# A change to a kernel

A Trainium2 kernel in raw Bass. Each change is traced through the code before it is run; then its result is given, and at the end why.

## The inputs

The reference program's inputs, by name, type and shape:

~~~text
L0_attn_x: float32 [2, 512, 256]
L0_attn_ln_gamma: float32 [256]
L0_attn_ln_beta: float32 [256]
L0_attn_expand: float32 [1088, 256]
L0_attn_project: float32 [256, 512]
L0_attn_pos_mult: float32 []
L0_ffn_router_w: float32 [32, 256]
L0_ffn_expert_bias: float32 [32]
L0_ffn_gate_w: float32 [32, 128, 256]
L0_ffn_up_w: float32 [32, 128, 256]
L0_ffn_down_w: float32 [32, 256, 128]
L0_ffn_shared_gate_w: float32 [128, 256]
L0_ffn_shared_up_w: float32 [128, 256]
L0_ffn_shared_down_w: float32 [256, 128]
~~~

## The kernel

This version passes the check below. Parts that the changes do not touch are left out, as marked.

~~~python
from contextlib import ExitStack
from itertools import islice
import concourse.bass as bass
from concourse import mybir
F32 = mybir.dt.float32
F16 = mybir.dt.float16
I32 = mybir.dt.int32
U32 = mybir.dt.uint32
ALU = mybir.AluOpType
ACT = mybir.ActivationFunctionType
AX = mybir.AxisListType.X
P = 128
B, S, D = 2, 512, 256
T = B * S // P
TB = S // P
DC = D // P
QK = D // 8
LOC = D
E, I, K = 32, 128, 4
EW = E + 1
SLOTS = 64
FAR = 1.0e30
EPS = 1e-5
ALPHA = 7.0
LN2 = 0.6931471805599453
AHEAD = 8
RING = 3
SQ_UP = 50
LN_EXP_SET = 6
UP = 64.0
WE = 2 * 2 * I + D
C_ID, C_LT, C_ONE, C_IOTA = 0, P, 2 * P, 3 * P
C_REL, C_MASK = 4 * P, 4 * P + S
C_TOK = C_MASK + S
C_PID = C_TOK + T
C_TRI = C_PID + 1
NCONST = C_TRI + 2 * E
X_QK, X_LIN, X_PRE, X_VAL = 0, 2 * QK, 2 * QK + LOC, 2 * QK + 2 * LOC
NEXP = 2 * QK + 4 * D
def attn_moe_program(nc, x, consts, small, rbias, expand, project, router, experts, out):
    x1_dram = nc.dram_tensor("x1_rows", [B * S, D], F32)
    y_dram = nc.dram_tensor("slot_rows", [SLOTS * P, D], F32)
    with ExitStack() as ctx:
        def sb(name, shape, dt=F32):
            return ctx.enter_context(nc.sbuf_tensor(name, shape, dt))
        def sem(name):
            return ctx.enter_context(nc.semaphore(name))
        bank = [ctx.enter_context(nc.psum_tensor(f"bank{n}", [P, 512], F32)) for n in range(8)]
        w_hi = sb("w_hi", [P, EW * WE], F16)
        w_lo = sb("w_lo", [P, EW * WE], F16)
        w_in = sb("w_in", [P, RING, WE])
        cst = sb("cst", [P, NCONST])
        sml = sb("sml", [P, 2 * DC + 1])
        bias_e = sb("bias_e", [P, E])
        ex_w = sb("ex_w", [P, DC, NEXP])
        pj_w = sb("pj_w", [P, 2 * DC, D])
        rt_w = sb("rt_w", [P, DC, E])
        x_sb = sb("x_sb", [P, T, D])
        z_sb = sb("z_sb", [P, T, D])
        x1 = z_sb
        hT = sb("hT", [P, DC, B * S])
        x1T = hT
        qT = sb("qT", [QK, B * S])
        kT = sb("kT", [QK, B * S])
        locT = sb("locT", [P, DC, B * S])
        val = sb("val", [P, T, D])
        gl = sb("gl", [P, 2, S])
        gv = sb("gv", [P, 2, D])
        bmat = sb("bmat", [P, S])
        s_sb = gl
        p_sb = sb("p_sb", [P, 2, S])
        pT = sb("pT", [P, S])
        aT = sb("aT", [P, 2, D])
        y1 = gv
# ... lines 75 to 79 left out
        pb = sb("pb", [P, 8])
        sc16 = sb("sc16", [P, 4 * P], F16)
        lg = sb("lg", [P, T, E])
        ra = sb("ra", [P, T, E])
# ... lines 84 to 89 left out
        topi = sb("topi", [P, T, 8], U32)
        topf = sb("topf", [P, T, K], F16)
        oh = sb("oh", [P, T, K, E], F16)
        prod = cst[:, C_REL:C_REL + T * K * E].rearrange("p (t k e) -> p t k e", t=T, k=K)
        pk = sb("pk", [P, T, K])
# ... lines 95 to 105 left out
        slot_t = sb("slot_t", [P, 2, T * K], I32)
        slot_r = sb("slot_r", [P, 2, T * K], F16)
        te_col = sb("te_col", [P, 1])
        te_row = sb("te_row", [1, SLOTS], I32)
        token = sb("token", [P, SLOTS], I32)
        ohr = ex_w[:, :, :].rearrange("p c n -> p (c n)")[:, 0:T * K * P // 2].bitcast(F16).rearrange("p (r n) -> p r n", n=T * K)
        idt = gl[:, :, :].rearrange("p a n -> p (a n)").bitcast(F16).rearrange("p (s n) -> p s n", n=T * K)
        xg = val
        y_sb = hT[:, 0, :].rearrange("p (a n) -> p a n", a=4)
        xT = hT[:, 1, :].bitcast(F16).rearrange("p (a n) -> p a n", a=4)
        work = x_sb[:, :, :].rearrange("p t d -> p (t d)")
        def ring(at, count, width):
            return work[:, at:at + count * width].rearrange("p (a n) -> p a n", a=count)
        gu, sg, hh = ring(0, 2, 2 * I), ring(4 * I, 2, I), ring(6 * I, 2, I)
        hTs = work[:, 8 * I:8 * I + 4 * P].bitcast(F16).rearrange("p (a n) -> p a n", a=4)
        shared = locT[:, :, :].rearrange("p c (t d) -> p (c t) d", d=D)
        yg = w_hi[:, 0:2 * T * K * D].bitcast(F32).rearrange("p (j d) -> p j d", d=D)
        acc = s_sb[:, :, 0:D]
        fin = p_sb[:, :, 0:D]
        ident = cst[:, C_ID:C_ID + P]
        before16 = sc16[:, P:2 * P]
        ones16 = sc16[:, 2 * P:3 * P]
# ... lines 128 to 169 left out
        r_act = sem("r_act")
        oh_ready = sem("oh_ready")
        pos_done = sem("pos_done")
        ntcol_ready = sem("ntcol_ready")
        start_done = sem("start_done")
        te_ready = sem("te_ready")
        ter_done = sem("ter_done")
        te_loaded = sem("te_loaded")
        slotr_ready = sem("slotr_ready")
        counted = sem("counted")
        tile1h_ready = sem("tile1h_ready")
        idt_ready = sem("idt_ready")
        ohr_ready = sem("ohr_ready")
        list_done = sem("list_done")
        token_ready = sem("token_ready")
        slots_ready = sem("slots_ready")
        gath = [sem(f"gath{n}") for n in range(AHEAD)]
        xt_done = sem("xt_done")
        xth_ready = sem("xth_ready")
        xt_ready = sem("xt_ready")
        gu_done = sem("gu_done")
        clipped = sem("clipped")
        silu_ready = sem("silu_ready")
        hh_ready = sem("hh_ready")
        hth_ready = sem("hth_ready")
        ht_ready = sem("ht_ready")
        dn_done = sem("dn_done")
        y_ready = sem("y_ready")
        y_stored = [sem(f"y_stored{n}") for n in range(4)]
        yg_in = [sem(f"yg_in{t}") for t in range(T - 1)]
        yg_last = [sem(f"yg_last{k}") for k in range(K)]
        shared_ready = sem("shared_ready")
        tail = sem("tail")
        var3_ready = sem("var3_ready")
        norm_ready = sem("norm_ready")
        rstd3_ready = sem("rstd3_ready")
        fin_ready = sem("fin_ready")
        out_stored = [sem(f"out_stored{n}") for n in range(2)]
        block = ctx.enter_context(nc.Block())
        JOBS = 5 + TB
        def released(n):
            b, j = divmod(n, JOBS)
            if j == 0:
                return qk_ready, 2 * b + 2
            if j in (1, 3):
                return gelu_ready, 6 * b + (j + 1) // 2
            return geglu_ready, 6 * b + (j // 2 if j < 5 else j - 2)
        def last_released(bank_no):
            return released(max(n for n in range(2 * JOBS) if 4 + n % 4 == bank_no))
        x_rows = x.rearrange("b (t p) d -> p (b t) d", p=P)
        out_rows = out.rearrange("b (t p) d -> p (b t) d", p=P)
        x1_rows = x1_dram.ap().rearrange("(t p) d -> t p d", p=P)
        y_rows = y_dram.ap()
        SLOT_RUN, SHARED_RUN = range(SLOTS), range(SLOTS, SLOTS + T)
        def among(tile, run):
            return not isinstance(tile, int) or tile in run
        def turn(t):
            b, i = divmod(t, TB)
            if b == B - 1:
                i = TB - 1 - i
            return b * TB + i, b, i
        LAG_PT, LAG_AV, LAG_PJ, LAG_FIN, LAG_XT, LAG_LG = 1, 2, 3, 4, 5, 6
        @block.sync
        def _(sp):
            sp.dma_start(x_sb[:, 0:TB, :], x_rows[:, 0:TB, :]).then_inc(ld_x[0], 16)
            sp.dma_start(cst[:, 0:P], consts[:, 0:P]).then_inc(ld_id, 16)
            sp.dma_start(sml[:, :], small).then_inc(ld_s, 16)
            sp.dma_start(ex_w[:, :, 0:X_VAL], expand[:, :, 0:X_VAL]).then_inc(ld_ex, 16)
            sp.dma_start(x_sb[:, TB:T, :], x_rows[:, TB:T, :]).then_inc(ld_x[1], 16)
            sp.dma_start(ex_w[:, :, X_VAL:NEXP], expand[:, :, X_VAL:NEXP]).then_inc(ld_val, 16)
            sp.dma_start(cst[:, P:NCONST], consts[:, P:NCONST]).then_inc(ld_c, 16)
            sp.dma_start(bias_e[:, :], rbias.to_broadcast([P, E])).then_inc(ld_b, 16)
            sp.dma_start(pj_w[:, :, :], project).then_inc(ld_pj, 16)
            sp.dma_start(rt_w[:, :, :], router).then_inc(ld_pj, 16)
            for e in range(RING):
                sp.dma_start(w_in[:, e, :], experts[:, e, :]).then_inc(ld_w[e], 16)
            with sp.Fori(1, EW // RING) as n:
                for j in range(RING):
                    sp.wait_ge(wlo_ready, RING * n + (j - RING + 1))
                    sp.dma_start(w_in[:, j, :], experts[:, bass.ds(RING * n + j, 1), :].rearrange("p o w -> p (o w)")).then_inc(ld_w[j], 16)
            for t in range(T):
                sp.wait_ge(x1_ready, t + 1)
                tile = turn(t)[0]
                sp.dma_start(x1_rows[tile], x1[:, tile, :]).then_inc(x1_stored, 16)
            with sp.Fori(0, SLOTS // 4) as n:
                for j in range(4):
                    sp.wait_ge(y_ready, 4 * n + (j + 1))
                    sp.dma_start(y_rows[bass.ds(n * (4 * P) + j * P, P), :], y_sb[:, j, :]).then_inc(y_stored[j], 16)
            for t in range(T):
                sp.wait_ge(fin_ready, t + 1)
# ... lines 260 to 263 left out
        def _(pool):
# ... lines 265 to 271 left out
            for m in range(SLOTS):
                if m >= AHEAD:
                    pool.wait_ge(xt_done, m - AHEAD + 1)
                pool.indirect_dma_start(
                    xg[:, m % AHEAD, :], None, x1_dram.ap(),
                    bass.IndirectOffsetOnAxis(ap=token[:, m:m + 1], axis=0)).then_inc(gath[m % AHEAD], 16)
            pool.wait_ge(slots_ready, 1)
            for j in range(4):
                pool.wait_ge(y_stored[j], 16 * SLOTS // 4)
            for t in range(T):
                for k in range(K):
                    n = t * K + k
                    pool.indirect_dma_start(
                        yg[:, n, :], None, y_rows,
                        bass.IndirectOffsetOnAxis(ap=slot_i[:, n:n + 1], axis=0)).then_inc(yg_in[t] if t < T - 1 else yg_last[k], 16)
        @block.tensor
        def _(pe):
            def turn_z(b):
                for c in range(DC):
                    for i in range(TB):
                        t = b * TB + i
                        pe.wait_ge(z_ready, t + 1)
                        mm = pe.transpose(bank[2 * b + c][:, i * P:(i + 1) * P],
                                          z_sb[:, t, c * P:(c + 1) * P], ident)
                    mm.then_inc(zt_done, 1)
            def expand_mm(n, rows, parts, lhs, rhs):
                if n >= 4:
                    pe.wait_ge(*released(n - 4))
                for c in range(DC):
                    mm = pe.matmul(bank[4 + n % 4][0:parts, 0:rows], lhs(c), rhs(c),
                                   start=(c == 0), stop=(c == DC - 1))
                mm.then_inc(ex_done, 1)
            pe.wait_ge(ld_id, 16)
            turn_z(0)
            for b in range(B):
# ... lines 307 to 310 left out
                for j, (at, width) in enumerate([(X_QK, 2 * QK), (X_PRE, P), (X_LIN, P),
                                                 (X_PRE + P, P), (X_LIN + P, P)]):
                    expand_mm(n + j, S, width, lambda c: ex_w[:, c, at:at + width], lambda c: hT[:, c, toks])
                if b == 0:
                    turn_z(1)
                pe.wait_ge(ld_val, 16)
                for i in range(TB):
                    t = b * TB + i
                    expand_mm(n + 5 + i, 2 * D, P, lambda c: hT[:, c, t * P:(t + 1) * P],
                              lambda c: ex_w[:, c, X_VAL:X_VAL + 2 * D])
            def scores(t):
                tile, b, i = turn(t)
                pe.wait_ge(qk_ready, 2 * (b + 1))
                if t >= 2:
                    pe.wait_ge(smax_ready, t - 1)
                pe.matmul(bank[t % 2][:, 0:(i + 1) * P], qT[:, tile * P:(tile + 1) * P],
                          kT[:, b * S:b * S + (i + 1) * P], start=True, stop=True).then_inc(sc_done, 1)
            def turn_probs(t):
                pe.wait_ge(p_ready, t + 1)
                if t >= 1:
                    pe.wait_ge(pt_ready, t)
                for j in range(turn(t)[2] + 1):
                    mm = pe.transpose(bank[2][:, j * P:(j + 1) * P], p_sb[:, t % 2, j * P:(j + 1) * P], ident)
                mm.then_inc(pt_done, 1)
            def attend(t):
                tile, b, i = turn(t)
                pe.wait_ge(pt_ready, t + 1)
                pe.wait_ge(geglu_ready, 6 * b + 3 + i)
                if t == 0:
                    pe.wait_ge(*last_released(4))
                else:
                    pe.wait_ge(at_ready, t)
                for v in range(2):
                    for j in range(i + 1):
                        mm = pe.matmul(bank[4][:, v * P:(v + 1) * P], val[:, b * TB + j, v * P:(v + 1) * P],
                                       pT[:, j * P:(j + 1) * P], start=(j == 0), stop=(j == i))
                mm.then_inc(av_done, 1)
            def project_mm(t):
                tile, b, i = turn(t)
                pe.wait_ge(at_ready, t + 1)
                pe.wait_ge(ld_pj, 32)
                if t == 0:
                    pe.wait_ge(*last_released(5))
                else:
                    pe.wait_ge(y1_ready, t)
                for c in range(2 * DC):
                    lhs = locT[:, c, tile * P:(tile + 1) * P] if c < DC else aT[:, t % 2, (c - DC) * P:(c - DC + 1) * P]
                    mm = pe.matmul(bank[5][:, 0:D], lhs, pj_w[:, c, :], start=(c == 0), stop=(c == 2 * DC - 1))
                mm.then_inc(pj_done, 1)
            def turn_x1(t):
                pe.wait_ge(x1_ready, t + 1)
                if t == 0:
                    pe.wait_ge(*last_released(6))
                else:
                    pe.wait_ge(x1t_ready, t)
                for c in range(DC):
                    mm = pe.transpose(bank[6][:, c * P:(c + 1) * P], x1[:, turn(t)[0], c * P:(c + 1) * P], ident)
                mm.then_inc(x1t_done, 1)
            def logits(t):
                tile, b, i = turn(t)
                pe.wait_ge(x1t_ready, t + 1)
                if t == 0:
                    pe.wait_ge(*last_released(7))
                for c in range(DC):
                    mm = pe.matmul(bank[7 if b else 3][:, i * E:(i + 1) * E], x1T[:, c, tile * P:(tile + 1) * P],
                                   rt_w[:, c, :], start=(c == 0), stop=(c == DC - 1))
                mm.then_inc(lg_done, 1)
            for s in range(T + LAG_LG):
                for lag, stage in ((0, scores), (LAG_LG, logits), (LAG_XT, turn_x1), (LAG_PJ, project_mm),
                                   (LAG_AV, attend), (LAG_PT, turn_probs)):
                    if 0 <= s - lag < T:
                        stage(s - lag)
            XT, GU, DN = (2, 7), (3, 4), (0, 1, 5, 6)
            def turn_rows(m, j, arrived):
                if isinstance(m, int) and m >= SLOTS:
                    rows = x1[:, m - SLOTS, :]
                else:
                    pe.wait_ge(gath[j % AHEAD], arrived)
                    rows = xg[:, j % AHEAD, :]
                for c in range(DC):
                    mm = pe.transpose(bank[XT[j % 2]][:, c * P:(c + 1) * P], rows[:, c * P:(c + 1) * P], ident)
                mm.then_inc(xt_done, 1)
            def three(dst, lefts, rights):
                n = len(lefts)
                for c in range(n):
                    for a_, b_ in ((0, 0), (0, 1), (1, 0)):
                        mm = pe.matmul(dst, lefts[c][a_], rights[c][b_], start=(c == 0 and a_ + b_ == 0),
                                       stop=(c == n - 1 and a_ == 1))
                return mm
            def gate_up_mm(m, j, w):
                pe.wait_ge(xt_ready, m + 1)
                xs = [[xT[:, j % 4, (part * DC + c) * P:(part * DC + c + 1) * P] for part in range(2)] for c in range(DC)]
                for side in range(2):
                    mm = three(bank[GU[j % 2]][:, side * I:side * I + P], w[side], xs)
                mm.then_inc(gu_done, 1)
            def down_mm(m, j, w):
                pe.wait_ge(ht_ready, m + 1)
                three(bank[DN[j % 4]][:, 0:D], [[hTs[:, j % 4, part * P:(part + 1) * P] for part in range(2)]],
                      w[2]).then_inc(dn_done, 1)
            def rank_mm(half):
                pe.wait_ge(oh_ready, half + 1)
                if half == 0:
                    pe.wait_ge(smax_ready, T - 1)
                for t in range(half * TB, (half + 1) * TB):
                    for k in range(K):
                        first = t == 0 and k == 0
                        n = T - t
                        rhs = oh[:, t, k, :].unsqueeze(1).to_broadcast([P, n, E])
                        pe.matmul(bank[0][:, (t + 1) * E:(T + 1) * E], ones16, rhs,
                                  start=first, stop=False, skip_group_check=True)
                        mm = pe.matmul(bank[0][:, t * E:(t + 1) * E], before16, oh[:, t, k, :],
                                       start=False, stop=(t == T - 1 and k == K - 1), skip_group_check=True)
                if half == 1:
                    mm.then_inc(pos_done, 1)
            def starts_mm():
                pe.wait_ge(ntcol_ready, 1)
                pe.wait_ge(smax_ready, T)
                pe.matmul(bank[1][:, 0:2 * E], ntcol[:, :].to_broadcast([E, P]), cst[0:E, C_TRI:C_TRI + 2 * E],
                          start=True, stop=True).then_inc(start_done, 1)
            def tile_experts_mm():
                pe.wait_ge(te_ready, 1)
                pe.matmul(bank[1][0:1, 0:P], te_col[:, :], ident, start=True, stop=True).then_inc(ter_done, 1)
            def token_list_mm():
                pe.wait_ge(ohr_ready, 1)
                for n in range(T * K):
                    if n % K == 0:
                        pe.wait_ge(idt_ready, n // K + 1)
                    mm = pe.matmul(bank[0][:, 0:SLOTS], ohr[:, :, n], idt[:, :, n],
                                   start=(n == 0), stop=(n == T * K - 1))
                mm.then_inc(list_done, 1)
            rank_mm(0)
            rank_mm(1)
            starts_mm()
            tile_experts_mm()
            token_list_mm()
            pe.wait_ge(te_loaded, 1)
            pe.wait_ge(wlo_ready, EW)
            pe.wait_ge(at_ready, T)
            pe.wait_ge(r_dve, 6)
            pe.wait_ge(token_ready, 1)
            def parts_at(e):
                def columns(at, width):
                    return [w[:, bass.ds(e + at, width)] for w in (w_hi, w_lo)]
                return [[columns(c * 2 * I + side * I, I) for c in range(DC)] for side in range(2)] + [[columns(DC * 2 * I, D)]]
            def weights_of(first, m, back, count):
                _, es = nc.values_load_multi_w_load_instructions(
                    te_row[0:1, bass.ds(m - back, back + count)], engines=[mybir.EngineType.PE],
                    min_val=0, max_val=(E - 1) * WE,
                    skip_runtime_bounds_check_because="the experts' numbers were bounded where they were counted")
                return {first - back + i: parts_at(e) for i, e in enumerate(es)}
            def step(m, j, run, weights, arrived):
                if among(m, run):
                    gate_up_mm(m, j, weights[j])
                if among(m + 2, run):
                    turn_rows(m + 2, j + 2, arrived[(j + 2) // AHEAD])
                if among(m - 4, run):
                    down_mm(m - 4, j, weights[j - 4])
            turn_rows(0, 0, 16)
            turn_rows(1, 1, 16)
            ws = weights_of(0, 0, 0, AHEAD)
            for m in range(AHEAD):
                step(m, m, SLOT_RUN, ws, [16, 32])
            with pe.Fori(1, SLOTS // AHEAD - 1) as n:
                ws = weights_of(0, AHEAD * n, 4, AHEAD)
                arrived = [pe.snap(16 * n + 16), pe.snap(16 * n + 32)]
                for j in range(AHEAD):
                    step(AHEAD * n + j, j, SLOT_RUN, ws, arrived)
            ws = weights_of(SLOTS - AHEAD, SLOTS - AHEAD, 4, AHEAD)
            for m in range(SLOTS - AHEAD, SLOTS + 4):
                step(m, m, SLOT_RUN, ws, {(m + 2) // AHEAD: 16 * SLOTS // AHEAD})
            turn_rows(SLOTS, SLOTS, None)
            turn_rows(SLOTS + 1, SLOTS + 1, None)
            ws = {m: parts_at(E * WE) for m in SHARED_RUN}
            for m in range(SLOTS, SLOTS + T + 4):
                step(m, m, SHARED_RUN, ws, {(m + 2) // AHEAD: None})
        @block.vector
        def _(dve):
            steps = [0]
            def mark(ins):
                steps[0] += 1
                ins.then_inc(vec, 1)
                return steps[0]
            def link(ins):
                dve.wait_ge(vec, mark(ins))
            def polish(cols):
                v, r, a, c = mv[:, cols, 1:2], rs[:, cols].unsqueeze(2), nt[:, cols, 0:1], nt[:, cols, 1:2]
                link(dve.scalar_tensor_tensor(out=a, in0=v, scalar=EPS, in1=r, op0=ALU.add, op1=ALU.mult))
                link(dve.scalar_tensor_tensor(out=c, in0=a, scalar=-0.5, in1=r, op0=ALU.mult, op1=ALU.mult))
                link(dve.scalar_tensor_tensor(out=r, in0=c, scalar=1.5, in1=r, op0=ALU.add, op1=ALU.mult))
            def split_lo(e):
                dve.wait_ge(whi_ready, e + 1)
                cols = slice(e * WE, (e + 1) * WE)
                dve.scalar_tensor_tensor(out=w_lo[:, cols], in0=w_in[:, e % RING, :], scalar=UP, in1=w_hi[:, cols],
                                         op0=ALU.mult, op1=ALU.subtract).then_inc(wlo_ready, 1)
            for b in range(B):
# ... lines 506 to 524 left out
            link(dve.scalar_tensor_tensor(out=bmat[:, :], in0=cst[:, C_REL:C_REL + S], scalar=pb[:, 3:4],
                                          in1=cst[:, C_MASK:C_MASK + S], op0=ALU.mult, op1=ALU.add))
            experts_left = iter(range(EW))
            for b in range(B):
                for _ in range(2):
# ... lines 530 to 584 left out
            def half(h):
                ts = slice(h * TB, (h + 1) * TB)
                return [b[:, ts, :] for b in (lg, ra, re_, rb, rc, score, sel)]
            def logits_out(h):
                l = half(h)[0]
                dve.wait_ge(lg_done, (h + 1) * TB)
                dve.tensor_copy(l, bank[7 if h else 3][:, 0:TB * E].rearrange("p (t e) -> p t e", e=E)).then_inc(r_dve, 1)
            def one_plus(h):
                l, a, e, u, d, q, c = half(h)
                dve.wait_ge(r_act, 3 * h + 1)
                dve.tensor_scalar(u, e, 1.0, None, ALU.add).then_inc(r_dve, 1)
                dve.wait_ge(r_dve, 3 * h + 2)
                link(dve.scalar_tensor_tensor(out=d, in0=u, scalar=-1.0, in1=e, op0=ALU.add, op1=ALU.subtract))
            def softplus(h):
                l, a, e, u, d, q, c = half(h)
                dve.wait_ge(r_act, 3 * h + 2)
                link(dve.scalar_tensor_tensor(out=a, in0=l, scalar=0.0, in1=a, op0=ALU.max, op1=ALU.add))
                link(dve.tensor_tensor(a, a, d, ALU.subtract))
                dve.tensor_scalar(a, a, 2.0 ** -110, None, ALU.max).then_inc(r_dve, 1)
            def root(h):
                l, a, e, u, d, q, c = half(h)
                dve.wait_ge(r_dve, 3 * h + 3)
                dve.wait_ge(r_act, 3 * h + 3)
                link(dve.tensor_tensor(e, a, u, ALU.mult))
                link(dve.scalar_tensor_tensor(out=d, in0=e, scalar=-0.5, in1=u, op0=ALU.mult, op1=ALU.mult))
                link(dve.scalar_tensor_tensor(out=q, in0=d, scalar=1.5, in1=e, op0=ALU.add, op1=ALU.mult))
            def greatest(h):
                l, a, e, u, d, q, c = half(h)
                link(dve.tensor_tensor(c, q, bias_e[:, :].unsqueeze(1).to_broadcast([P, TB, E]), ALU.add))
                for t in range(h * TB, (h + 1) * TB):
                    ins = dve.max(top[:, t, :], sel[:, t, :])
                link(ins)
            def one_hots(h):
                ts = slice(h * TB, (h + 1) * TB)
                for t in range(h * TB, (h + 1) * TB):
                    ins = dve.max_index(topi[:, t, :], top[:, t, :], sel[:, t, :])
                link(ins)
                link(dve.tensor_copy(topf[:, ts, :], topi[:, ts, 0:K]))
                dve.tensor_tensor(oh[:, ts, :, :],
                                  iota16[:, 0:E].unsqueeze(1).unsqueeze(1).to_broadcast([P, TB, K, E]),
                                  topf[:, ts, :].unsqueeze(3).to_broadcast([P, TB, K, E]),
                                  ALU.is_equal).then_inc(oh_ready, 1)
            def chosen_scores(h):
                ts = slice(h * TB, (h + 1) * TB)
                dve.wait_ge(oh_ready, h + 1)
                link(dve.tensor_tensor(prod[:, ts, :, :], oh[:, ts, :, :],
                                       score[:, ts, :].unsqueeze(2).to_broadcast([P, TB, K, E]), ALU.mult))
                link(dve.tensor_reduce(pk[:, ts, :], prod[:, ts, :, :], AX, ALU.add))
            def shares():
                link(dve.tensor_reduce(psum_k[:, :, 0:1], pk[:, :, :], AX, ALU.add))
                link(dve.tensor_scalar(psum_k[:, :, 0:1], psum_k[:, :, 0:1], 1e-20, None, ALU.add))
                link(dve.reciprocal(psum_k[:, :, 1:2], psum_k[:, :, 0:1]))
                link(dve.tensor_tensor(pk[:, :, :], pk[:, :, :], psum_k[:, :, 1:2].to_broadcast([P, T, K]), ALU.mult))
            def count_tiles():
                dve.wait_ge(pos_done, 1)
                link(dve.tensor_scalar(ntile_i[:, :], bank[0][:, T * E:(T + 1) * E], float(P - 1), None, ALU.add))
                link(dve.tensor_scalar(ntile_j[:, :], ntile_i[:, :], 7, None, ALU.logical_shift_right))
                link(dve.tensor_copy(ntile[:, :], ntile_j[:, :]))
                dve.tensor_tensor_reduce(ntd[:, :], ntile[0:E, :], ident[0:E, 0:E], 1.0, 0.0, ALU.mult, ALU.add,
                                         ntcol[:, :]).then_inc(ntcol_ready, 1)
            def tile_experts():
                dve.wait_ge(start_done, 1)
                dve.tensor_scalar(base[:, :], bank[1][:, 0:E], float(P), None, ALU.mult)
                link(dve.tensor_copy(ends[:, :], bank[1][:, E:2 * E]))
                link(dve.tensor_scalar(ends[:, :], ends[:, :], cst[:, C_PID:C_PID + 1], None, ALU.is_le, ALU.add,
                                       accum_out=te_col[:, :]))
                dve.tensor_scalar(te_col[:, :], te_col[:, :], float(E - 1), None, ALU.min).then_inc(te_ready, 1)
            def find_slots():
                link(dve.tensor_tensor(posb[:, :, :], bank[0][:, 0:T * E].rearrange("p (t e) -> p t e", e=E),
                                       base[:, :].unsqueeze(1).to_broadcast([P, T, E]), ALU.add))
                link(dve.tensor_tensor(prod[:, :, :, :], oh[:, :, :, :],
                                       posb[:, :, :].unsqueeze(2).to_broadcast([P, T, K, E]), ALU.mult))
                link(dve.tensor_reduce(slot_f[:, :].rearrange("p (t k) -> p t k", k=K), prod[:, :, :, :], AX, ALU.add))
                link(dve.tensor_copy(slot_i[:, :], slot_f[:, :]))
                dve.tensor_scalar(slot_t[:, 0, :], slot_i[:, :], 7, None, ALU.logical_shift_right)
                link(dve.tensor_scalar(slot_t[:, 1, :], slot_i[:, :], P - 1, None, ALU.bitwise_and))
                dve.tensor_copy(slot_r[:, :, :], slot_t[:, :, :]).then_inc(slotr_ready, 1)
                dve.wait_ge(slotr_ready, 1)
            def expert_rows():
                dve.wait_ge(ter_done, 1)
                dve.tensor_scalar(te_row[:, :], bank[1][0:1, 0:SLOTS], float(WE), None, ALU.mult).then_inc(te_loaded, 1)
            def list_operands():
                dve.wait_ge(counted, 2)
                dve.tensor_tensor(idt[:, :, :], idt[:, :, :],
                                  slot_r[:, 0, :].unsqueeze(1).to_broadcast([P, SLOTS, T * K]), ALU.is_equal).then_inc(tile1h_ready, 1)
                dve.tensor_tensor(ohr[:, :, :], ohr[:, :, :],
                                  slot_r[:, 1, :].unsqueeze(1).to_broadcast([P, P, T * K]), ALU.is_equal).then_inc(ohr_ready, 1)
            def token_list():
                dve.wait_ge(list_done, 1)
                dve.tensor_copy(token[:, :], bank[0][:, 0:SLOTS]).then_inc(token_ready, 1)
            def low_xT(m, j):
                dve.wait_ge(xth_ready, m + 1)
                dve.tensor_tensor(xT[:, j % 4, D:2 * D], bank[(2, 7)[j % 2]][:, 0:D], xT[:, j % 4, 0:D],
                                  ALU.subtract).then_inc(xt_ready, 1)
            def clip(m, j):
                dve.wait_ge(gu_done, m + 1)
                dve.tensor_scalar(gu[:, j % 2, :], bank[(3, 4)[j % 2]][:, 0:2 * I], ALPHA * UP, -ALPHA * UP,
                                  ALU.min, ALU.max).then_inc(clipped, 1)
            def low_hT(m, j):
                dve.wait_ge(hth_ready, m + 1)
                dve.tensor_tensor(hTs[:, j % 4, P:2 * P], hh[:, j % 2, :], hTs[:, j % 4, 0:P],
                                  ALU.subtract).then_inc(ht_ready, 1)
            def gate_times_up(m, j):
                dve.wait_ge(silu_ready, m + 1)
                dve.tensor_tensor(hh[:, j % 2, :], sg[:, j % 2, :], gu[:, j % 2, I:2 * I], ALU.mult).then_inc(hh_ready, 1)
            for s in range(T + LAG_LG):
                attention_step(s)
                if s == TB + LAG_LG:
                    one_plus(0)
                for e in islice(experts_left, min(s, 2)):
                    split_lo(e)
                if s == TB + LAG_LG - 1:
                    logits_out(0)
                if s == TB + LAG_LG:
                    softplus(0)
                if s == TB + LAG_LG + 1:
                    root(0)
            dve.wait_ge(consts_ready, 1)
            dve.wait_ge(ld_b, 16)
            greatest(0)
            logits_out(1)
            one_hots(0)
            one_plus(1)
            softplus(1)
            root(1)
            greatest(1)
            one_hots(1)
            chosen_scores(1)
            count_tiles()
            tile_experts()
            find_slots()
            expert_rows()
            list_operands()
            token_list()
            chosen_scores(0)
            shares()
            dve.drain().then_inc(slots_ready, 1)
            def shared_rows(m):
                dve.wait_ge(dn_done, m + 1)
                dve.scalar_tensor_tensor(out=shared[:, m - SLOTS, :], in0=bank[(0, 1, 5, 6)[m % 4]][:, 0:D], scalar=1.0 / (UP * UP),
                                         in1=x1[:, m - SLOTS, :], op0=ALU.mult, op1=ALU.add).then_inc(shared_ready, 1)
            def step(m, j, run):
                if run == SHARED_RUN and among(m - 5, run):
                    shared_rows(m - 5)
                if among(m - 1, run):
                    gate_times_up(m - 1, j + 3)
                if among(m - 2, run):
                    low_hT(m - 2, j + 2)
                if among(m, run):
                    clip(m, j)
                if among(m + 2, run):
                    low_xT(m + 2, j + 2)
            low_xT(0, 0)
            low_xT(1, 1)
            for m in range(4):
                step(m, m, SLOT_RUN)
            with dve.Fori(1, SLOTS // 4 - 1) as n:
                for j in range(4):
                    step(4 * n + j, j, SLOT_RUN)
            for m in range(SLOTS - 4, SLOTS + 2):
                step(m, m, SLOT_RUN)
            low_xT(SLOTS, SLOTS)
            low_xT(SLOTS + 1, SLOTS + 1)
            for m in range(SLOTS, SLOTS + T + 5):
                step(m, m, SHARED_RUN)
            dve.wait_ge(shared_ready, T)
            done = [0]
            def mark(ins):
                ins.then_inc(tail, 1)
                done[0] += 1
                return done[0]
            def add_expert(t, k, before):
                a = acc[:, t % 2, :]
                if t == T - 1:
                    dve.wait_ge(yg_last[k], 16)
                elif k == 0:
                    dve.wait_ge(yg_in[t], 16 * K)
                if k == 0 and t >= 2:
                    dve.wait_ge(fin_ready, t - 1)
                if k > 0:
                    dve.wait_ge(tail, before)
                return mark(dve.scalar_tensor_tensor(
                    out=a, in0=yg[:, t * K + k, :], scalar=pk[:, t, k:k + 1],
                    in1=shared[:, t, :] if k == 0 else a, op0=ALU.mult, op1=ALU.add))
            def polish_part(t, i, before):
                v, r, a, c = mv[:, t, 1:2], rs[:, t:t + 1], nt[:, t, 0:1], nt[:, t, 1:2]
                if i == 0:
                    dve.wait_ge(rstd3_ready, t + 1)
                    return mark(dve.scalar_tensor_tensor(out=a, in0=v, scalar=EPS, in1=r, op0=ALU.add, op1=ALU.mult))
                dve.wait_ge(tail, before)
                if i == 1:
                    return mark(dve.scalar_tensor_tensor(out=c, in0=a, scalar=-0.5, in1=r, op0=ALU.mult, op1=ALU.mult))
                if i == 2:
                    return mark(dve.scalar_tensor_tensor(out=r, in0=c, scalar=1.5, in1=r, op0=ALU.add, op1=ALU.mult))
                dve.scalar_tensor_tensor(out=a, in0=mv[:, t, 0:1], scalar=-1.0, in1=r,
                                         op0=ALU.mult, op1=ALU.mult).then_inc(norm_ready, 1)
# ... lines 781 to 792 left out
        def _(act):
            steps = [0]
            def link(ins):
                steps[0] += 1
                ins.then_inc(act_, 1)
                act.wait_ge(act_, steps[0])
            def rstd(cols, ready):
                r = rs[:, cols].unsqueeze(2)
                act.activation(r, mv[:, cols, 1:2], ACT.Ln, bias=EPS).then_inc(act_, 1)
                steps[0] += 1
                act.wait_ge(act_, steps[0])
                act.activation(r, r, ACT.Exp, scale=-0.5).then_inc(ready, 1)
            def load_ln_exp():
                act.add_instruction(mybir.InstLoadActFuncSet(
                    act_func_set_id=LN_EXP_SET, name=nc.get_next_instruction_name(), engine=mybir.EngineType.Activation))
            def split_hi(e):
                act.wait_ge(ld_w[e % RING], 16 * (e // RING + 1))
                act.activation(w_hi[:, e * WE:(e + 1) * WE], w_in[:, e % RING, :], ACT.Copy, scale=UP).then_inc(whi_ready, 1)
            def copy_hT(b):
                for c in range(DC):
                    act.wait_ge(zt_done, b * DC + c + 1)
                    act.activation(hT[:, c, b * S:(b + 1) * S], bank[2 * b + c][:, :], ACT.Identity,
                                   bias=sml[:, DC + c:DC + c + 1], scale=sml[:, c:c + 1]).then_inc(h_ready, 1)
            load_ln_exp()
            act.wait_ge(var_ready, 1)
# ... lines 818 to 826 left out
            for b in range(B):
                n = b * JOBS
                cols = slice(b * S, (b + 1) * S)
                act.wait_ge(ex_done, n + 1)
                act.activation(qT[:, cols], bank[4 + n % 4][0:QK, :], ACT.Copy, scale=-float(QK) ** -0.5).then_inc(qk_ready, 1)
                act.activation(kT[:, cols], bank[4 + n % 4][QK:2 * QK, :], ACT.Copy).then_inc(qk_ready, 1)
                split_hi(next(experts_left))
                split_hi(next(experts_left))
# ... lines 835 to 851 left out
            def exps(t):
                tile, b, i = turn(t)
                w = (i + 1) * P
                act.wait_ge(smax_ready, t + 1)
                if t >= 2:
                    act.wait_ge(pt_done, t - 1)
                act.activation(p_sb[:, t % 2, 0:w], s_sb[:, t % 2, 0:w], ACT.Exp, bias=mxs[:, tile, 0:1], scale=-1.0,
                               accum_out=mxs[:, tile, 1:2]).then_inc(exp_ready, 1)
            def copy_pT(t):
                tile, b, i = turn(t)
                w = (i + 1) * P
                act.wait_ge(pt_done, t + 1)
                if t >= 1:
                    act.wait_ge(av_done, t)
                act.activation(pT[:, 0:w], bank[2][:, 0:w], ACT.Copy).then_inc(pt_ready, 1)
            def copy_aT(t):
                act.wait_ge(av_done, t + 1)
                if t >= 2:
                    act.wait_ge(pj_done, t - 1)
                act.activation(aT[:, t % 2, :], bank[4][:, 0:D], ACT.Copy).then_inc(at_ready, 1)
            def rstd2(t):
                act.wait_ge(y1_ready, t + 1)
                tile = turn(t)[0]
                rstd(slice(tile, tile + 1), rstd2_ready)
            def copy_x1T(t):
                tile = turn(t)[0]
                act.wait_ge(x1t_done, t + 1)
                act.wait_ge(ex_done, 2 * JOBS)
                act.activation(x1T[:, :, tile * P:(tile + 1) * P], bank[6][:, 0:D].rearrange("p (c n) -> p c n", c=DC),
                               ACT.Copy).then_inc(x1t_ready, 1)
            def exp_of_logits(h):
                ts = slice(h * TB, (h + 1) * TB)
                act.wait_ge(r_dve, 3 * h + 1)
                link(act.activation(ra[:, ts, :], lg[:, ts, :], ACT.Abs))
                act.activation(re_[:, ts, :], ra[:, ts, :], ACT.Exp, scale=-1.0).then_inc(r_act, 1)
            def ln_of_sum(h):
                ts = slice(h * TB, (h + 1) * TB)
                act.wait_ge(r_dve, 3 * h + 2)
                act.activation(ra[:, ts, :], rb[:, ts, :], ACT.Ln).then_inc(r_act, 1)
            def inverse_root(h):
                ts = slice(h * TB, (h + 1) * TB)
                act.wait_ge(r_dve, 3 * h + 3)
                link(act.activation(rb[:, ts, :], ra[:, ts, :], ACT.Ln, scale=2.0 ** SQ_UP))
                act.activation(rb[:, ts, :], rb[:, ts, :], ACT.Exp, scale=-0.5, bias=0.5 * SQ_UP * LN2).then_inc(r_act, 1)
            for s in range(T + LAG_LG):
                for lag, stage in ((LAG_XT, copy_x1T), (None, split_hi), (LAG_AV, copy_aT), (LAG_PJ, rstd2),
                                   (LAG_PT, copy_pT), (0, exps), (None, split_hi)):
                    if lag is None:
                        for e in islice(experts_left, int(s >= 1)):
                            stage(e)
                    elif 0 <= s - lag < T:
                        stage(s - lag)
                if s == TB + LAG_LG - 1:
                    exp_of_logits(0)
                if s == TB + LAG_LG:
                    ln_of_sum(0)
                if s == TB + LAG_LG + 1:
                    inverse_root(0)
            exp_of_logits(1)
            ln_of_sum(1)
            inverse_root(1)
            act.wait_ge(tile1h_ready, 1)
            for t in range(T):
                part = idt[:, :, t * K:(t + 1) * K]
                act.activation(part, part, ACT.Copy, scale=cst[:, C_TOK + t:C_TOK + t + 1]).then_inc(idt_ready, 1)
            def high_xT(m, j):
                act.wait_ge(xt_done, m + 1)
                act.activation(xT[:, j % 4, 0:D], bank[(2, 7)[j % 2]][:, 0:D], ACT.Copy).then_inc(xth_ready, 1)
            def silu(m, j):
                act.wait_ge(clipped, m + 1)
                act.activation(sg[:, j % 2, :], gu[:, j % 2, 0:I], ACT.Silu, scale=1.0 / UP).then_inc(silu_ready, 1)
            def high_hT(m, j):
                act.wait_ge(hh_ready, m + 1)
                act.activation(hTs[:, j % 4, 0:P], hh[:, j % 2, :], ACT.Copy).then_inc(hth_ready, 1)
            def copy_y(m, j):
                if not (isinstance(m, int) and m < 4):
                    act.wait_ge(y_stored[j % 4], 16 * (m // 4) if isinstance(m, int) else 4 * m - 4 * (j % 4))
                act.wait_ge(dn_done, m + 1)
                act.activation(y_sb[:, j % 4, :], bank[(0, 1, 5, 6)[j % 4]][:, 0:D], ACT.Copy, scale=1.0 / (UP * UP)).then_inc(y_ready, 1)
            def step(m, j, run):
                if run == SLOT_RUN and among(m - 5, run):
                    copy_y(m - 5, j + 3)
                if among(m - 1, run):
                    silu(m - 1, j + 3)
                if among(m - 2, run):
                    high_hT(m - 2, j + 2)
                if among(m + 2, run):
                    high_xT(m + 2, j + 2)
            high_xT(0, 0)
            high_xT(1, 1)
            for m in range(12):
                step(m, m, SLOT_RUN)
            with act.Fori(3, SLOTS // 4 - 1) as n:
                for j in range(4):
                    step(4 * n + j, j, SLOT_RUN)
            for m in range(SLOTS - 4, SLOTS + 5):
                step(m, m, SLOT_RUN)
            high_xT(SLOTS, SLOTS)
            high_xT(SLOTS + 1, SLOTS + 1)
            for m in range(SLOTS, SLOTS + T + 2):
                step(m, m, SHARED_RUN)
            load_ln_exp()
            def finish(t):
                act.wait_ge(norm_ready, t + 1)
                if t >= 2:
                    act.wait_ge(out_stored[t % 2], 16 * (t // 2))
                act.activation(fin[:, t % 2, :], acc[:, t % 2, :], ACT.Identity,
                               bias=nt[:, t, 0:1], scale=rs[:, t:t + 1]).then_inc(fin_ready, 1)
            for t in range(T + 1):
                if t >= 1:
# ... lines 962 to 965 left out
def _constants(np):
# ... lines 967 to 980 left out
    c[:, C_TRI + E:C_TRI + 2 * E] = p <= e
    return c
def kernel(**inputs):
    import numpy as np
    import concourse.bacc as bacc
    from concourse.bass_utils import run_bass_kernel_spmd as run
    a = {k: np.asarray(v) for k, v in inputs.items()}
    def chunked(w, lead):
        return w.T.reshape(lead, P, w.shape[0]).transpose(1, 0, 2)
    ex = a["L0_attn_expand"]
    loc, value = 2 * QK, 2 * QK + LOC
    pre = 2 * QK + 2 * D
    ex = np.concatenate([ex[0:2 * QK], ex[loc:loc + D], ex[pre:pre + D], ex[value:value + D], ex[pre + D:pre + 2 * D]])
    gate = np.concatenate([a["L0_ffn_gate_w"], a["L0_ffn_shared_gate_w"][None]])
    up = np.concatenate([a["L0_ffn_up_w"], a["L0_ffn_shared_up_w"][None]])
    dn = np.concatenate([a["L0_ffn_down_w"], a["L0_ffn_shared_down_w"][None]])
    gu = np.concatenate([gate, up], axis=1)
    gu = gu.transpose(2, 0, 1).reshape(DC, P, EW, 2 * I).transpose(1, 2, 0, 3).reshape(P, EW, 2 * 2 * I)
    small = np.concatenate([a["L0_attn_ln_gamma"].reshape(DC, P).T, a["L0_attn_ln_beta"].reshape(DC, P).T,
                            np.broadcast_to(a["L0_attn_pos_mult"].reshape(1, 1), (P, 1))], axis=1)
# ... lines 1001 to 1012 left out
    args = {k: nc.dram_tensor(f"in_{k}", v.shape, mybir.dt.from_np(v.dtype), kind="ExternalInput").ap()
            for k, v in arrays.items()}
    args["out"] = nc.dram_tensor("out_0", (B, S, D), F32, kind="ExternalOutput").ap()
# ... lines 1016 to 1019 left out
~~~

## The check

Each version is built for the chip and then run in the instruction-level simulator with its race detector on. The run must end, and the outputs must be finite and agree with the reference within bounds. A version can fail by a data race, a semaphore race, a deadlock, NaN or inf, wrong values, a read of memory that it has not written, or a refusal by the build. The simulator fills memory that was never written with NaN and refuses most reads of bytes that still belong to an earlier tile.

## Change 1, to the kernel above

~~~diff
--- before.py
+++ after.py
@@ -46,8 +46,14 @@
         def sem(name):
             return ctx.enter_context(nc.semaphore(name))
         bank = [ctx.enter_context(nc.psum_tensor(f"bank{n}", [P, 512], F32)) for n in range(8)]
-        w_hi = sb("w_hi", [P, EW * WE], F16)
-        w_lo = sb("w_lo", [P, EW * WE], F16)
+        w_parts, w_from = [], {}
+        for part in range(2):
+            start = -(-nc.sbuf_base // 32) * 32
+            w_parts.append(sb("w_hi" if part == 0 else "w_lo", [P, EW * WE], F16))
+            for at in range(0, 2 * DC * I + 1, I):
+                w_from[part, at] = nc.alloc_sbuf_tensor_at(f"w{part}_from{at}", [P, EW * WE - at], F16,
+                                                           offset=start + 2 * at)
+        w_hi, w_lo = w_parts
         w_in = sb("w_in", [P, RING, WE])
         cst = sb("cst", [P, NCONST])
         sml = sb("sml", [P, 2 * DC + 1])
@@ -450,7 +456,7 @@
             pe.wait_ge(token_ready, 1)
             def parts_at(e):
                 def columns(at, width):
-                    return [w[:, bass.ds(e + at, width)] for w in (w_hi, w_lo)]
+                    return [w_from[part, at][:, bass.ds(e, width)] for part in range(2)]
                 return [[columns(c * 2 * I + side * I, I) for c in range(DC)] for side in range(2)] + [[columns(DC * 2 * I, D)]]
             def weights_of(first, m, back, count):
                 _, es = nc.values_load_multi_w_load_instructions(
~~~

### Trace

1. The hunks in order.
   - Hunk 1 keeps `w_hi` and `w_lo` at `[P, EW * WE]` F16, but allocates them in a loop. It reads `nc.sbuf_base` before each and places further F16 tensors `w_from[part, at]` at `offset=start + 2 * at`, with rows of `EW * WE - at` elements.
   - Hunk 2 makes the PE operands read `w_from[part, at][:, bass.ds(e, width)]` where they read `w[:, bass.ds(e + at, width)]`. No semaphore, bank, loop or wait is altered.

2. Which keys exist? I = 128 and DC = 2, so `range(0, 2 * DC * I + 1, I)` is range(0, 513, 128): 0, 128, 256, 384, 512. `parts_at` asks for `c * 2 * I + side * I`, which is 0 and 128 for c = 0 and 256 and 384 for c = 1, and for `DC * 2 * I` = 512. Every key is present for both parts.

3. Do old and new addresses agree? The old element e + at of a row lies at start + 2(e + at) bytes. The new element e of a tensor based at start + 2·at lies at start + 2·at + 2e, the same byte. With e = 0, at = 384, both give start + 768. With e = 768 (expert 1), at = 512, both give start + 2560. This holds if `start` is where the next `sb` lands.

4. Is `start` that place? `w_hi` is the first `sb` of the kernel, and `start` rounds the current base up to 32 bytes. WE = 512 + 256 = 768 and EW = 33, so a row is 25344 elements = 50688 bytes = 1584 × 32. If the base advances by the row, `w_lo` begins on a multiple of 32 with no gap. The base is read again for part 1, so a base moved by the placed tensors would also be followed. The allocator itself is not printed; a 32-byte granule is consistent with the code's rounding.

5. Do views stay within their rows? The dynamic maximum is `(E - 1) * WE` = 31 × 768 = 23808. For at = 512 the row is 24832 and the end is 23808 + 256 = 24064. The shared expert uses the constant E·WE = 24576: at = 512 ends at 24832, exactly the row; at = 384 ends at 24704 of 24960; at = 0 ends at 24704 of 25344. None runs past.

6. Does a shorter row disturb the partition step? The Trainium skill's SBUF page says that an operand's partitions come from dim 0, stepping exactly one row of the tensor, and later dims step inside the partition. Each view uses its own tensor's whole dim 0 and one unit-step column dim. All 128 partitions sit at the same byte offset. The F16 start is 2·(multiple of 128) plus 2e, so it is element-aligned.

7. Who writes these bytes before PE reads them? `split_hi` writes `w_hi[:, e * WE:(e + 1) * WE]` and raises `whi_ready`; `split_lo` waits on it, writes `w_lo` and raises `wlo_ready`. PE executes `pe.wait_ge(wlo_ready, EW)`, all 33, before the first `gate_up_mm`. The last `split_lo` follows the last `whi_ready`, so both halves are ordered by semaphore, independent of the tensor's name.

8. Who overwrites them later? `yg` covers `w_hi` elements 0 to 2·8·4·256 = 16384. Its gathers wait for each `y_stored[j]` at 16·64/4 = 256, and each stored tile follows `dn_done`. PE finishes matmuls in program order per the skill's TensorE page, so slot reads of `w_hi` are over. Shared-expert reads start at element 24576, above 16384, so they do not touch `yg`. Aliased storage leaves this order intact.

9. Loop trips. First: `weights_of(0, 0, 0, AHEAD)` loads eight e values. Middle, n = 3: slots 20 to 31 are loaded through `m - back` = 20, count 12, and keyed -4 to 7; `weights[j - 4]` finds its key. Last: SLOTS - 4 = 60 to 63 are reached by the key range 52 to 63. The registers now serve directly without the + at, so no more values are live than before.

10. Space. The placed tensors cover bytes of `w_hi` and `w_lo`; by explicit offset they demand no extra room. If the builder charged them, ten rows near 50 KB each would overflow, but placement at a given offset speaks against that. The names `w0_from0` to `w1_from512` are distinct. The partly omitted `kernel` and `_constants` do not bear on this.

11. The riskiest access is PE's `w_from[1, at]` read, resting on `start` matching `w_lo`'s base; the 32-multiple row of 50688 bytes and the fresh base read close it, and `wlo_ready` orders it. The remaining doubt is builder treatment of overlapping tensors. The forecast is a pass.

Verdict before the run: it passes the check (chance of passing: 88 in 100).

### Result

The version read memory that it had not written, or went out of bounds.

~~~text
RuntimeError: Attempt to read data for sbuf tensor w0_from0_49 (id: 7) accessed memory that's potentially conflicting with
  - w_hi (line 45, 
~~~

## Why change 1 failed

Another version passed the same check. Against the failing version (the hunks that bear on the fault; 8 others are left out):

~~~diff
--- before.py
+++ after.py
@@ -46,14 +47,8 @@
         def sem(name):
             return ctx.enter_context(nc.semaphore(name))
         bank = [ctx.enter_context(nc.psum_tensor(f"bank{n}", [P, 512], F32)) for n in range(8)]
-        w_parts, w_from = [], {}
-        for part in range(2):
-            start = -(-nc.sbuf_base // 32) * 32
-            w_parts.append(sb("w_hi" if part == 0 else "w_lo", [P, EW * WE], F16))
-            for at in range(0, 2 * DC * I + 1, I):
-                w_from[part, at] = nc.alloc_sbuf_tensor_at(f"w{part}_from{at}", [P, EW * WE - at], F16,
-                                                           offset=start + 2 * at)
-        w_hi, w_lo = w_parts
+        w_hi = sb("w_hi", [P, EW * WE], F16)
+        w_lo = sb("w_lo", [P, EW * WE], F16)
         w_in = sb("w_in", [P, RING, WE])
         cst = sb("cst", [P, NCONST])
         sml = sb("sml", [P, 2 * DC + 1])
@@ -455,9 +456,7 @@
             pe.wait_ge(r_dve, 6)
             pe.wait_ge(token_ready, 1)
             def parts_at(e):
-                def columns(at, width):
-                    return [w_from[part, at][:, bass.ds(e, width)] for part in range(2)]
-                return [[columns(c * 2 * I + side * I, I) for c in range(DC)] for side in range(2)] + [[columns(DC * 2 * I, D)]]
+                return [[w[:, bass.ds(e + c * 2 * I, D)] for w in (w_hi, w_lo)] for c in range(DC + 1)]
             def weights_of(first, m, back, count):
                 _, es = nc.values_load_multi_w_load_instructions(
                     te_row[0:1, bass.ds(m - back, back + count)], engines=[mybir.EngineType.PE],
~~~

The message rejects a read through `w0_from0_49` because its bytes conflict with `w_hi`. `w_from[part, at] = nc.alloc_sbuf_tensor_at(...)` creates separate tensors over that storage, but in the printed code the weights are written by `split_hi`, as `w_hi[:, e * WE:(e + 1) * WE]`, and by `split_lo`, as `w_lo`; the later gathers into `yg` also go through `w_hi`. No printed line writes under a `w_from` name.

The first weight operand of the first `gate_up_mm` is `lefts[0][0]` with side 0: part 0, at 0, which is `w_from[0, 0]`, the tensor named. That this is the exact instruction is likely; the message is cut off.

The repair deletes the placed tensors and has `parts_at` read `w[:, bass.ds(e + c * 2 * I, D)] for w in (w_hi, w_lo)`. Writer and reader then share a tensor, which cures the fault rather than hiding it.

On a chip, the SBUF page describes an operand as a start address with steps and counts, with no tensor name. `pe.wait_ge(wlo_ready, EW)` orders the writes first. If `start` equals the real base, which the printed code suggests but does not prove, the same bytes are read and only the checker objects. Not run on a chip.

The trace in hindsight. Step 7 fell short. It showed that `split_hi` writes `w_hi` and that `wlo_ready` orders the read, then concluded that the order was "independent of the tensor's name". Semaphore order is indeed independent of it, but the simulator's ownership check is not. Step 8 repeated this with "Aliased storage leaves this order intact", and step 11 left the overlap as a remaining doubt about the builder, although the refusal came from a read. Step 11 also named `w_from[1, at]` as the riskiest access and called it closed by the matching base, while the message names `w_from[0, 0]` and the match of bases does not answer it.

The check's text says that the simulator refuses most reads of bytes that still belong to an earlier tile. Searching for a writer of any `w_from` entry finds none. The kernel's other reuses, such as `yg = w_hi[:, 0:2 * T * K * D].bitcast(F32)`, are views of one allocated tensor, unlike the separately allocated `w_from` ones.

The arithmetic recounts correctly: keys 0 to 512, rows of 50688 bytes, the end at 24832, and 256 for `y_stored`. Step 4's equality of `start` with the allocated base remains an inference, since the allocator is not printed; the reported conflict with `w_hi` shows overlap, not equal bases.

To carry over. When a change places a second SBUF tensor over an existing one by explicit offset, check which tensor each written byte was written through: in this simulator, for most reads, matching addresses and correct semaphore waits do not let a separately allocated tensor read another's bytes.
